# A change to a kernel

A Trainium2 kernel in raw Bass. Each change is traced through the code before it is run; then its result is given, and at the end why.

## The inputs

From the reference program:

~~~python
kernel_name = 'mk_xattn_ffn_d1_seqx_r4_0d354f'
~~~

The reference program's inputs, by name, type and shape:

~~~text
x: float32 [4, 512, 256]
ctx_1024: float32 [4, 512, 256]
mask_Bx1x1xS2_ff0: float32 [4, 1, 1, 512]
L0_xattn_W_Q: float32 [16, 256, 64]
L0_xattn_W_K: float32 [16, 256, 64]
L0_xattn_W_V: float32 [16, 256, 64]
L0_xattn_W_O: float32 [16, 64, 256]
L0_xattn_b_Q: float32 [16, 64]
L0_xattn_b_K: float32 [16, 64]
L0_xattn_b_V: float32 [16, 64]
L0_xattn_b_O: float32 [256]
L0_ffn_shared_w1: float32 [512, 256]
L0_ffn_shared_w2: float32 [256, 512]
L0_ffn_expert_w1: float32 [8, 512, 256]
L0_ffn_expert_w2: float32 [8, 256, 512]
L0_ffn_router_w: float32 [8, 256]
L0_ffn_ln_gamma: float32 [256]
L0_ffn_ln_beta: float32 [256]
~~~

## The kernel

This version passes the check below. Parts that the changes do not touch are left out, as marked.

~~~python
from contextlib import ExitStack
import concourse.bass as bass
from concourse import mybir
F32 = mybir.dt.float32
F32R = mybir.dt.float32r
U32 = mybir.dt.uint32
I32 = mybir.dt.int32
ALU = mybir.AluOpType
ACT = mybir.ActivationFunctionType
AX = mybir.AxisListType
P = 128
B, S, D = 4, 512, 256
T = B * S
NT = T // P
# ... lines 15 to 20 left out
NE = 8
# ... lines 22 to 44 left out
def attention_seen_keys(nc, x, ctx_t, mask, wkqv, bkq_d, ident_d, zt, xh, xl, lowest, future):
    ctx = ExitStack()
    with ctx:
        def sb(name, shape, dt=F32):
            return ctx.enter_context(nc.sbuf_tensor(name, shape, dt))
        def sem(name):
            return ctx.enter_context(nc.semaphore(name))
# ... lines 52 to 85 left out
        s_const = sem("s_const")
        s_xin = [sem(f"s_xin{b}") for b in range(B)]
        s_mask, s_fut, s_low, s_tile = sem("s_mask"), sem("s_fut"), sem("s_low"), sem("s_tile")
        s_cin = [sem(f"s_cin{k}") for k in range(2)]
        s_zero, s_gp, s_tab, passed = sem("s_zero"), sem("s_gp"), sem("s_tab"), sem("passed")
        s_bn, s_agg, s_ve, s_rstd, s_xn = (sem(n) for n in ("s_bn", "s_agg", "s_ve", "s_rstd", "s_xn"))
        s_xt, s_xh, s_xl, s_chi, s_clo = (sem(n) for n in ("s_xt", "s_xh", "s_xl", "s_chi", "s_clo"))
        s_wkq, s_wv, s_skq, s_sv = (sem(n) for n in ("s_wkq", "s_wv", "s_skq", "s_sv"))
        s_proj, s_hi, s_lo = sem("s_proj"), sem("s_hi"), sem("s_lo")
        s_sc, s_dg, s_max, s_nm, s_exp, s_rc, s_nrm = (sem(n) for n in ("s_sc", "s_dg", "s_max", "s_nm", "s_exp", "s_rc", "s_nrm"))
        s_t, s_ph, s_pl, s_z, s_zc, s_za = (sem(n) for n in ("s_t", "s_ph", "s_pl", "s_z", "s_zc", "s_za"))
        s_zo = [sem("s_zo0"), sem("s_zo1")]
# ... lines 98 to 167 left out
        def _(pool):
# ... lines 169 to 212 left out
            for i in range(QT):
                pool.wait_ge(s_tile, i + 1)
                dg = madd[:, :, S_OFF[i] + P * i:S_OFF[i] + P * (i + 1)]
                pool.tensor_tensor(dg, dg, ignore[:].rearrange("p (o n) -> p o n", o=1).to_broadcast([P, B, P]), ALU.add).then_inc(s_tab, 1)
# ... lines 217 to 394 left out
        def _(dve):
# ... lines 396 to 399 left out
            def moments(b):
# ... lines 401 to 407 left out
                dve.tensor_scalar(var_eps[:, b % 2], mv[:, b % 2, :, 1], EPS, None, ALU.add).then_inc(s_ve, 1)
# ... lines 409 to 432 left out
            dve.tensor_scalar(future[:, :, 0:QT - 1], tilemax[:, :, 1:QT], IGNORE, W8, ALU.add, ALU.mult).then_inc(s_fut, 1)
            dve.wait_ge(s_tab, B)
            seen2 = seen[:].rearrange("p (a c) -> p a c", a=1).to_broadcast([P, 2, P])
            def low(turn, which, u, last_turn):
# ... lines 437 to 439 left out
                if which == K_:
                    dve.scalar_tensor_tensor(out=kl[:, u % 2, :], in0=src, scalar=bkq[:, K_:K_ + 1],
                                             in1=kh[:, u % 2, :].bitcast(F32), op0=ALU.add, op1=ALU.subtract).then_inc(s_lo, 1)
                elif which == Q_:
                    for s in range(2):
                        rows = slice(s * DH, (s + 1) * DH)
                        dve.scalar_tensor_tensor(out=ql[rows, u % 2, s, :], in0=src[rows, :], scalar=bkq[rows, Q_:Q_ + 1],
                                                 in1=qh[rows, u % 2, s, :].bitcast(F32), op0=ALU.add,
# ... lines 448 to 451 left out
            def hide_future(turn, n, part):
# ... lines 453 to 455 left out
                else:
                    dg = sps[:, 1:3, :].rearrange("p a c -> p (a c)")[:, 256:256 + 640 + P]
                    dg = bass.AP(dg.tensor, dg.offset, [list(dg.ap[0]), [640, 2], [1, P]])
                dve.tensor_tensor(dg, dg, seen2, ALU.mult).then_inc(s_dg, 1)
            def masked_max(turn, n):
# ... lines 461 to 463 left out
                for i in range(QT):
                    bank, col = SB_[i]
                    dve.tensor_tensor_reduce(out=sc[:, n % NSB, S_OFF[i]:S_OFF[i] + S_W[i]],
                                             in0=sps[:, bank, col:col + S_W[i]],
                                             in1=madd[:, u, S_OFF[i]:S_OFF[i] + S_W[i]],
                                             scale=1.0, scalar=-3.0e38, op0=ALU.add, op1=ALU.max,
# ... lines 470 to 485 left out
            def z_add(turn, n):
# ... lines 487 to 489 left out
                dve.tensor_tensor(zz[rows, u % 2, :], zps[DH:P, :], zz[rows, u % 2, :], ALU.add).then_inc(s_za, 1)
# ... lines 491 to 512 left out
def attention_all_keys(nc, ap, zt, xh, xl, lowest, future):
    ctx = ExitStack()
    with ctx:
        def sb(name, shape, dt=F32):
            return ctx.enter_context(nc.sbuf_tensor(name, shape, dt))
        def sem(name):
            return ctx.enter_context(nc.semaphore(name))
# ... lines 520 to 541 left out
        a_in, a_gp, a_near, a_count, a_again, passed = (sem(n) for n in (
            "a_in", "a_gp", "a_near", "a_count", "a_again", "a_passed"))
        a_ld, a_kqv, a_copy, a_vt, a_sc, a_vec, a_nm, a_exp, a_p, a_pt, a_ptc, a_z, a_out = (sem(n) for n in (
# ... lines 545 to 619 left out
        def _(dve):
            dve.memset(ones[:], 1.0).then_inc(a_near, 1)
            dve.scalar_tensor_tensor(out=near[:], in0=lowest[:], scalar=-W8 * FAR_BELOW, in1=future[:],
                                     op0=ALU.add, op1=ALU.is_lt).then_inc(a_near, 1)
            dve.wait_ge(a_near, 2)
            dve.tensor_reduce(nears[:], near[:].rearrange("p b i -> p (b i)"), AX.X, ALU.add).then_inc(a_near, 1)
# ... lines 626 to 631 left out
            def turn(hp, b, at):
# ... lines 633 to 640 left out
                link(dve.tensor_scalar(later[:], mask[:], IGNORE, W8, ALU.add, ALU.mult))
                dve.wait_ge(a_kqv, at(a_kqv, 1))
                for which in (0, 1):
                    dve.tensor_scalar(kqv[:, which, :], pps[:, which, :], bias[:, bass.ds(hp, 1), which], None, ALU.add).then_inc(a_copy, 1)
# ... lines 645 to 647 left out
                for g, (s, i) in enumerate(UNITS):
                    diag = slice(i * P, (i + 1) * P)
                    dve.wait_ge(a_sc, at(a_sc, g + 1))
                    if i:
                        link(dve.tensor_tensor(sc[:, 0:i * P], sps[:, 0:i * P], past[:, 0:i * P], ALU.add))
                    link(dve.tensor_tensor(sc[:, diag], sps[:, diag], seen[:], ALU.mult))
                    link(dve.tensor_tensor(sc[:, diag], sc[:, diag], ignore[:], ALU.add))
                    link(dve.tensor_tensor(sc[:, diag], sc[:, diag], past[:, diag], ALU.add))
# ... lines 656 to 668 left out
NB = NT + NE - 1
NA = NT + NB
NS = NT // 2
def feed_forward(nc, ap, zt, rows_in, rows_out, out):
    with ExitStack() as ctx:
        def sb(name, shape, dt=F32):
            return ctx.enter_context(nc.sbuf_tensor(name, shape, dt))
        keep = {
            "x2": sb("x2", [P, NT, D]),
            "h": sb("h", [P, NT, D]),
            "slot": sb("slot", [P, NT], U32),
            "prob": sb("prob", [P, NT]),
# ... lines 681 to 689 left out
        run_experts(nc, rows_in, rows_out, out, **keep)
def route(nc, ap, zt, rows_in, x2, h, slot, prob, expert, six, ident, t1, t2, s1, s2):
    ctx = ExitStack()
    with ctx:
        def sb(name, shape, dt=F32):
            return ctx.enter_context(nc.sbuf_tensor(name, shape, dt))
        def sem(name):
            return ctx.enter_context(nc.semaphore(name))
# ... lines 698 to 714 left out
        before = sb("before", [P, P])
# ... lines 716 to 719 left out
        hot = sb("hot", [P, NT, NE])
        count = sb("count", [P, 2, NT, NE])
        filled = sb("filled", [P, NE, NT])
        ends = sb("ends", [P, 2, NE])
        first = sb("first", [P, NE])
        pos = sb("pos", [P, NT, NE])
        fslot = sb("fslot", [P, NT])
        ended = sb("ended", [P, NB, NE])
        ends_before = sb("ends_before", [P, NB])
# ... lines 729 to 738 left out
        cps = last_ps[:, 256:512].rearrange("p (a t e) -> p a t e", a=2, t=NT)
        r_in, r_gp, r_x, r_bv, r_bo, passed, r_fill = (sem(n) for n in (
            "r_in", "r_gp", "r_x", "r_bv", "r_bo", "r_passed", "r_fill"))
        r_in2, r_x2 = sem("r_in2"), sem("r_x2")
        r_z = [sem("r_z0"), sem("r_z1")]
        r_w = [sem(f"r_w{k}") for k in range(3)]
        r_abs, r_add, r_sum, r_size, r_big, r_t, r_t2 = (sem(n) for n in (
            "r_abs", "r_add", "r_sum", "r_size", "r_big", "r_t", "r_t2"))
        r_o, r_res, r_dve, r_link, r_ve, r_pow, r_n2, r_hg, r_h, r_ht, r_hc, r_log, r_e, r_ez = (sem(n) for n in (
            "r_o", "r_res", "r_dve", "r_link", "r_ve", "r_pow", "r_n2", "r_hg", "r_h", "r_ht", "r_hc", "r_log", "r_e", "r_ez"))
        r_hot, r_cnt, r_tail, r_rows, r_hx = sem("r_hot"), sem("r_cnt"), sem("r_tail"), sem("r_rows"), sem("r_hx")
# ... lines 750 to 767 left out
        def _(sp):
# ... lines 769 to 779 left out
            sp.dma_start(x2[:, 0:QT], xv[:, 0:QT]).then_inc(r_x, 16)
# ... lines 781 to 783 left out
            sp.dma_start(x2[:, QT:], xv[:, QT:]).then_inc(r_x2, 16)
            turns(sp, turn)
            sp.wait_ge(r_gp, 1)
            sp.dma_start(rows_in[NS * P:(NS + NB) * P].rearrange("(n p) d -> p n d", p=P),
                         zero[:].rearrange("p (o d) -> p o d", o=1).to_broadcast([P, NB, D])).then_inc(r_fill, 16)
            sp.wait_ge(r_fill, 16)
        @block.gpsimd
        def _(pool):
# ... lines 792 to 807 left out
            def scale_shift(b):
# ... lines 809 to 813 left out
                pool.tensor_tensor(hx[:], hb, rows[:, 2:3, :].to_broadcast([P, QT, D]), ALU.add).then_inc(r_h, 1)
            def size_sums(b, k):
# ... lines 816 to 819 left out
                pool.tensor_tensor(wsum[:, k, 0:F], a1[:, 0], a1[:, 1], ALU.add).then_inc(r_add, 1)
                pool.tensor_tensor(wsum[:, k, F:], a2[:, 0], a2[:, 1], ALU.add).then_inc(r_add, 1)
                for j in range(2, FT):
                    wait_alone(pool, r_add, at(b, r_add, 4 * k + j), passed)
                    pool.tensor_tensor(wsum[:, k, F:], wsum[:, k, F:], a2[:, j], ALU.add).then_inc(r_add, 1)
            def less(b, k):
                wait_alone(pool, r_big, at(b, r_big, 4 * k + 4), passed)
                e = bass.ds(b * WK + k, 1)
# ... lines 828 to 906 left out
        def _(act):
# ... lines 908 to 911 left out
            def router_in(b, loop_half=False):
# ... lines 913 to 917 left out
                at_row = b * S if loop_half else (NB * P + b * S)
                act.dma_start(rows_in[bass.ds(at_row, S)].rearrange("(t p) d -> p t d", p=P),
# ... lines 920 to 938 left out
        def _(dve):
# ... lines 940 to 942 left out
            dve.tensor_tensor(rows[:, 0, :], rows[:, 0, :], wps[:, 1, 0:D], ALU.add).then_inc(r_bv, 1)
            def tile(v, b, t):
                return v[:, bass.ds(b * QT + t, 1), :].rearrange("p o d -> p (o d)")
            def residual(b, t):
                dve.wait_ge(r_o, at(b, r_o, t + 1))
                dve.tensor_tensor(tile(x2, b, t), ops[:, bank(t), 0:D], tile(x2, b, t), ALU.add).then_inc(r_res, 1)
            def norms(b):
                wait_alone(dve, r_res, at(b, r_res, QT), passed)
                for t in range(QT):
                    dve.bn_stats(stats[:, t, :], tile(x2, b, t)).then_inc(r_dve, 1)
# ... lines 953 to 956 left out
                dve.tensor_scalar(ve[:], mv[:, :, 1], 1.0 + EPS, EPS * EPS, ALU.mult, ALU.add).then_inc(r_ve, 1)
                dve.wait_ge(r_pow, at(b, r_pow, 1))
                for t in range(QT):
                    last = dve.tensor_scalar(tile(h, b, t), tile(x2, b, t), mv[:, t, 0:1], rstd[:, t:t + 1], ALU.subtract, ALU.mult)
                last.then_inc(r_n2, 1)
            def weights(b, k):
                e = bass.ds(b * WK + k, 1)
# ... lines 964 to 977 left out
            def softmax(b):
# ... lines 979 to 993 left out
                link(dve.tensor_reduce(es, e, AX.X, ALU.add))
# ... lines 995 to 997 left out
                link(dve.scalar_tensor_tensor(out=cand, in0=below, scalar=float(NE), in1=iota, op0=ALU.mult, op1=ALU.add))
# ... lines 999 to 1002 left out
                weights(b, 0)
                residual(b + 1, 0)
                weights(b, 1)
                residual(b + 1, 1)
                residual(b + 1, 2)
                weights(b, 2)
                residual(b + 1, 3)
                norms(b + 1)
                softmax(b)
            dve.wait_ge(r_x, 16)
            for t in range(QT):
                residual(0, t)
            norms(0)
            dve.wait_ge(r_x2, 16)
            turns(dve, turn)
            softmax(B - 1)
            dve.wait_ge(r_cnt, 1)
            done = [0]
            def link(ins):
                done[0] += 1
                ins.then_inc(r_tail, 1)
                dve.wait_ge(r_tail, done[0])
            rank, total = cps[:, 0], cps[:, 1]
            link(dve.tensor_copy(count[:, 0], total))
            src, dst = 0, 1
            for k in (1, 2, 4, 8):
                link(dve.tensor_copy(count[:, dst, 0:k], count[:, src, 0:k]))
                link(dve.tensor_tensor(count[:, dst, k:], count[:, src, k:], count[:, src, 0:NT - k], ALU.add))
                src, dst = dst, src
            counts = count[:, src, NT - 1, :]
            link(dve.scalar_tensor_tensor(out=filled[:], in0=numbers[:, 0:NT].rearrange("p (o n) -> p o n", o=1).to_broadcast([P, NE, NT]),
                                          scalar=float(P), in1=counts.rearrange("p (n o) -> p n o", o=1).to_broadcast([P, NE, NT]),
                                          op0=ALU.mult, op1=ALU.is_lt))
            link(dve.tensor_reduce(first[:], filled[:], AX.X, ALU.add))
            link(dve.tensor_copy(ends[:, 0], first[:]))
            a, z = 0, 1
            for k in (1, 2, 4):
                link(dve.tensor_copy(ends[:, z, 0:k], ends[:, a, 0:k]))
                link(dve.tensor_tensor(ends[:, z, k:], ends[:, a, k:], ends[:, a, 0:NE - k], ALU.add))
                a, z = z, a
            end = ends[:, a].rearrange("p (o n) -> p o n", o=1)
            link(dve.tensor_tensor(first[:], ends[:, a], first[:], ALU.subtract))
            link(dve.tensor_tensor(pos[:], count[:, src], total, ALU.subtract))
            link(dve.tensor_tensor(pos[:], pos[:], rank, ALU.add))
            link(dve.scalar_tensor_tensor(out=pos[:], in0=first[:].rearrange("p (o n) -> p o n", o=1).to_broadcast([P, NT, NE]),
                                          scalar=float(P), in1=pos[:], op0=ALU.mult, op1=ALU.add))
            link(dve.tensor_tensor(pos[:], pos[:], hot[:], ALU.mult))
            link(dve.tensor_reduce(fslot[:], pos[:], AX.X, ALU.add))
            link(dve.tensor_scalar(slot[:], fslot[:], float(NS * P), None, ALU.add))
            link(dve.tensor_tensor(ended[:], numbers[:, 0:NB].rearrange("p (n o) -> p n o", o=1).to_broadcast([P, NB, NE]),
                                   end.to_broadcast([P, NB, NE]), ALU.is_ge))
            link(dve.tensor_reduce(ends_before[:], ended[:], AX.X, ALU.add))
            link(dve.tensor_scalar(fexp[:], numbers[:], 0.0, None, ALU.mult))
            link(dve.tensor_scalar(fexp[:, NS:NS + NB], ends_before[:], 1.0, float(NE), ALU.add, ALU.min))
            link(dve.tensor_copy(expert[:], fexp[:]))
            link(dve.scalar_tensor_tensor(out=two[:], in0=fexp[:, 1:], scalar=16.0, in1=fexp[:, 0:NA - 1], op0=ALU.mult, op1=ALU.add))
            link(dve.scalar_tensor_tensor(out=rest[:], in0=two[:, 4:], scalar=256.0, in1=two[:, 2:NA - 3], op0=ALU.mult, op1=ALU.add))
            link(dve.scalar_tensor_tensor(out=six[:], in0=rest[:], scalar=256.0, in1=two[:, 0:NA - 5], op0=ALU.mult, op1=ALU.add))
            assert done[0] == TAIL, done[0]
TAIL = 33
def run_experts(nc, rows_in, rows_out, out, x2, h, slot, prob, expert, six, ident, t1, t2, s1, s2):
    ctx = ExitStack()
    with ctx:
        def sb(name, shape, dt=F32):
            return ctx.enter_context(nc.sbuf_tensor(name, shape, dt))
        def ps(name):
            return ctx.enter_context(nc.psum_tensor(name, [P, 2, 512], F32))
        def sem(name):
            return ctx.enter_context(nc.semaphore(name))
        hb = sb("hb", [P, 2, D])
        hh, hl = sb("hh", [P, 2, KT, P], F32R), sb("hl", [P, 2, KT, P], F32R)
        zf = sb("zf", [P, 2, F])
        gf = sb("gf", [P, 2, F])
        gh, gl = sb("gh", [P, 2, FT, P], F32R), sb("gl", [P, 2, FT, P], F32R)
        yb = sb("yb", [P, 2, D])
        ysh = sb("ysh", [P, NT, D])
        yrt = sb("yrt", [P, NT, D])
        hps, fps, gps, yps = ps("hps3"), ps("fps"), ps("gps"), ps("yps")
        f_ld = [sem("f_ld0"), sem("f_ld1")]
        f_st = [sem("f_st0"), sem("f_st1")]
        f_ht, f_hh, f_hl, f_f, f_z, f_silu, f_gt, f_gh, f_gl, f_y, f_yb, passed = (sem(n) for n in (
            "f_ht", "f_hh", "f_hl", "f_f", "f_z", "f_silu", "f_gt", "f_gh", "f_gl", "f_y", "f_yb", "f_passed"))
        f_sh = [sem(f"f_sh{k}") for k in range(NS + 1)]
        f_rt, f_sct = sem("f_rt"), sem("f_sct")
        f_mid, f_sum, f_out = sem("f_mid"), sem("f_sum"), sem("f_out")
        UN = 4
        LEAD = range(-4, NS - 3)
        BODY = (NA - 2 - LEAD.stop) // UN
        assert LEAD.stop + UN * BODY == NA - 2
        def after(eng, s, n):
            j, m = n
            if not isinstance(j, int) or UN * j + m >= 0:
                eng.wait_ge(s, j * UN + (m + 1))
        def after_dma(eng, s, n):
            j, m = n
            if not isinstance(j, int) or UN * j + m >= 0:
                eng.wait_ge(s[m % 2], j * (16 * UN // 2) + 16 * (m // 2 + 1))
        def there(n):
            j, m = n
            return not isinstance(j, int) or 0 <= UN * j + m < NA
        def number(n):
            return n[0] * UN + n[1]
        def schedule(eng, step, with_experts=False):
            def one(n):
                return eng.value_load(expert[0:1, bass.ds(number(n), 1)], min_val=0, max_val=NE)
            def at(m):
                return (lambda k: (0, m + k),) + ((one,) if with_experts else ())
            for m in LEAD:
                step(*at(m))
            with eng.Fori(0, BODY) as j:
                found = ()
                if with_experts:
                    w = eng.value_load(six[0:1, bass.ds(j * UN + LEAD.stop - 1, 1)], min_val=0, max_val=NE * 0x111111)
                    found = (lambda n: ((w >> 4 * (n[1] - LEAD.stop + 1)) & 15).with_bounds(min_val=0, max_val=NE),)
                for m in range(LEAD.stop, LEAD.stop + UN):
                    step(lambda k, m=m: (j, m + k), *found)
            for m in (NA - 2, NA - 1, NA):
                step(*at(m))
# ... lines 1121 to 1135 stand in the diff
                    sp.dma_start(hb[:, n[1] % 2], rows_in.rearrange("(n p) d -> n p d", p=P)[number(n)]).then_inc(f_ld[n[1] % 2], 16)
            for m in LEAD:
                step(lambda k, m=m: (0, m + k))
            with sp.Fori(0, BODY - 1) as j:
                for m in range(LEAD.stop, LEAD.stop + UN):
# ... lines 1141 to 1150 stand in the diff
                sp.dma_start(ysh[:, t], sh[:, n]).then_inc(f_sh[t - NS + 1], 16)
            for t in range(NT):
                sp.wait_ge(f_sum, t + 1)
                sp.dma_start(out.rearrange("(t p) d -> t p d", p=P)[t], x2[:, t, :]).then_inc(f_out, 16)
            sp.wait_ge(f_out, 16 * NT)
        @block.gpsimd
# ... lines 1157 to 1168 stand in the diff
                n = i(2)
                if there(n):
                    k = n[1] % 2
                    after_dma(pe, f_ld, n)
                    after(pe, f_hl, i(0))
                    for kt in range(KT):
                        last = pe.transpose(hps[:, k, kt * P:(kt + 1) * P], hb[:, k, kt * P:(kt + 1) * P], ident[:])
                    last.then_inc(f_ht, 1)
                n = i(1)
                if there(n):
                    k = n[1] % 2
                    e = block_expert(n)
                    after(pe, f_hl, n)
                    after(pe, f_z, i(-1))
                    parts = [(v, kt) for kt in range(KT) for v in (hh, hl)]
                    for v, kt in parts:
                        last = pe.matmul(fps[:, k, :], v[:, k, kt, :], t1[:, bass.ds(e, 1), kt, :].rearrange("p o n -> p (o n)"),
                                         start=((v, kt) == parts[0]), stop=((v, kt) == parts[-1]))
                    last.then_inc(f_f, 1)
                n = i(0)
                if there(n):
                    k = n[1] % 2
                    after(pe, f_silu, n)
                    after(pe, f_gl, i(-2))
                    for j in range(FT):
                        last = pe.transpose(gps[:, k, j * P:(j + 1) * P], gf[:, k, j * P:(j + 1) * P], ident[:])
                    last.then_inc(f_gt, 1)
                n = i(-1)
                if there(n):
                    k = n[1] % 2
                    e = block_expert(n)
                    after(pe, f_gl, n)
                    after(pe, f_yb, i(-3))
                    parts = [(v, j) for j in range(FT) for v in (gh, gl)]
                    for v, j in parts:
                        last = pe.matmul(yps[:, k, 0:D], v[:, k, j, :], t2[:, bass.ds(e, 1), j, :].rearrange("p o n -> p (o n)"),
                                         start=((v, j) == parts[0]), stop=((v, j) == parts[-1]))
                    last.then_inc(f_y, 1)
            schedule(pe, step, True)
        @block.scalar
        def _(act):
            def step(i):
                n = i(2)
                if there(n):
                    k = n[1] % 2
                    after(act, f_ht, n)
                    after(act, f_f, i(0))
                    act.activation(hh[:, k].rearrange("p t n -> p (t n)"), hps[:, k, 0:D], ACT.Copy).then_inc(f_hh, 1)
                n = i(0)
                if there(n):
                    k = n[1] % 2
                    after(act, f_gt, n)
                    after(act, f_y, i(-2))
                    act.activation(gh[:, k].rearrange("p t n -> p (t n)"), gps[:, k, :], ACT.Copy).then_inc(f_gh, 1)
                n = i(1)
                if there(n):
                    k = n[1] % 2
                    after(act, f_z, n)
                    after(act, f_gt, i(-1))
                    act.activation(gf[:, k], zf[:, k], ACT.Silu).then_inc(f_silu, 1)
            schedule(act, step)
        @block.vector
        def _(dve):
            def step(i, block_expert):
                n = i(2)
                if there(n):
                    k = n[1] % 2
                    after(dve, f_hh, n)
                    dve.tensor_tensor(hl[:, k].rearrange("p t n -> p (t n)"), hps[:, k, 0:D],
                                      hh[:, k].bitcast(F32).rearrange("p t n -> p (t n)"), ALU.subtract).then_inc(f_hl, 1)
                n = i(1)
                if there(n):
                    k = n[1] % 2
                    e = block_expert(n)
                    after(dve, f_f, n)
                    after(dve, f_silu, i(-1))
                    dve.tensor_tensor(zf[:, k], fps[:, k, :], s1[:, bass.ds(e, 1), :].rearrange("p o n -> p (o n)"), ALU.mult).then_inc(f_z, 1)
                n = i(0)
                if there(n):
                    k = n[1] % 2
                    after(dve, f_gh, n)
                    dve.tensor_tensor(gl[:, k].rearrange("p t n -> p (t n)"), gps[:, k, :],
                                      gh[:, k].bitcast(F32).rearrange("p t n -> p (t n)"), ALU.subtract).then_inc(f_gl, 1)
                n = i(-1)
                if there(n):
                    k = n[1] % 2
                    e = block_expert(n)
                    after(dve, f_y, n)
                    after_dma(dve, f_st, i(-3))
                    dve.tensor_tensor(yb[:, k], yps[:, k, 0:D], s2[:, bass.ds(e, 1), :].rearrange("p o n -> p (o n)"), ALU.mult).then_inc(f_yb, 1)
            schedule(dve, step, True)
            dve.wait_ge(f_rt, 16 * NT)
            for t in range(NT):
                if t < NS:
                    dve.wait_ge(f_mid, 1)
                else:
                    dve.wait_ge(f_sh[t - NS + 1], 16)
                    dve.tensor_tensor(x2[:, t, :], x2[:, t, :], ysh[:, t], ALU.add).then_inc(f_mid, 1)
                    dve.wait_ge(f_mid, t - NS + 2)
                dve.scalar_tensor_tensor(out=x2[:, t, :], in0=yrt[:, t], scalar=prob[:, t:t + 1], in1=x2[:, t, :],
                                         op0=ALU.mult, op1=ALU.add).then_inc(f_sum, 1)
def kernel(**inputs):
    import numpy as _np
    import concourse.bacc as _bacc
    from concourse import mybir as _mybir
    from concourse.bass_utils import run_bass_kernel_spmd as _run
    a = {k: _np.asarray(v) for k, v in inputs.items()}
    c = _np.ascontiguousarray
    wkqv = _np.stack([a[f"L0_xattn_W_{n}"] for n in "KQV"])
    wkqv = wkqv.reshape(3, HP, 2, KT, P, DH).transpose(1, 4, 0, 3, 2, 5)
    bkq = _np.stack([a[f"L0_xattn_b_{n}"] for n in "KQ"]).reshape(2, HP, P).transpose(2, 1, 0)
    ffn = "L0_ffn_"
    w1 = _np.concatenate([a[ffn + "shared_w1"][None], a[ffn + "expert_w1"]]).reshape(NE + 1, F, KT, P).transpose(0, 3, 2, 1)
    w2 = _np.concatenate([a[ffn + "shared_w2"][None], a[ffn + "expert_w2"]]).reshape(NE + 1, D, FT, P).transpose(0, 3, 2, 1)
    arrays = {
        "x": c(a["x"].reshape(T, D)),
        "ctx_t": c(a["ctx_1024"].reshape(T, KT, P).transpose(2, 1, 0)),
        "mask": c(_np.broadcast_to(a["mask_Bx1x1xS2_ff0"].reshape(B, 1, S), (B, P, S))),
        "wkqv": c(wkqv.reshape(HP, P, 3, KT, P)),
        "bkq": c(bkq),
        "bv": c(a["L0_xattn_b_V"].reshape(HP, P).T),
        "ident": _np.eye(P, dtype=_np.float32),
        "wo": c(a["L0_xattn_W_O"].reshape(HP, P, D).transpose(1, 0, 2)),
        "rows": c(_np.broadcast_to(_np.stack([a["L0_xattn_b_O"], a[ffn + "ln_gamma"], a[ffn + "ln_beta"]]), (P, 3, D))),
        "w": c(_np.concatenate([w1.reshape(NE + 1, P, KT * F), w2.reshape(NE + 1, P, FT * D)], axis=2)),
        "wr": c(a[ffn + "router_w"].reshape(NE, KT, P).transpose(2, 1, 0)),
    }
    nc = _bacc.Bacc("TRN2", target_bir_lowering=False, num_devices=1)
    ap = {n: nc.dram_tensor(f"in_{n}", v.shape, _mybir.dt.from_np(v.dtype), kind="ExternalInput").ap() for n, v in arrays.items()}
    out = nc.dram_tensor("out", (T, D), _mybir.dt.float32, kind="ExternalOutput").ap()
    zt = nc.dram_tensor("zt", (HP, P, T), _mybir.dt.float32, kind="Internal").ap()
    attention(nc, ap, zt)
    rows_in, rows_out = (nc.dram_tensor(n, (NA * P, D), _mybir.dt.float32, kind="Internal").ap() for n in ("rows_in", "rows_out"))
    feed_forward(nc, ap, zt, rows_in, rows_out, out)
    r = _run(nc, [{f"in_{n}": v for n, v in arrays.items()}], core_ids=[0])
    return _np.asarray(r.results[0]["out"]).reshape(B, S, D)
~~~

## The check

Each version is built for the chip and then run in the instruction-level simulator with its race detector on. The run must end, and the outputs must be finite and agree with the reference within bounds. A version can fail by a data race, a semaphore race, a deadlock, NaN or inf, wrong values, a read of memory that it has not written, or a refusal by the build. The simulator fills memory that was never written with NaN and refuses most reads of bytes that still belong to an earlier tile.

## Change 1, to the kernel above

~~~diff
--- before.py
+++ after.py
@@ -1121,15 +1121,22 @@
         block = ctx.enter_context(nc.Block())
         @block.sync
         def _(sp):
+            sh = rows_out.rearrange("(t p) d -> p t d", p=P)
             def store(n):
                 after(sp, f_yb, n)
                 sp.dma_start(rows_out.rearrange("(n p) d -> n p d", p=P)[number(n)], yb[:, n[1] % 2]).then_inc(f_st[n[1] % 2], 16)
+            def fetch_first_half():
+                for n in (NS - 2, NS - 1):
+                    sp.wait_ge(f_st[n % 2], 16 * (n // 2 + 1))
+                sp.dma_start(ysh[:, 0:NS], sh[:, 0:NS]).then_inc(f_sh[0], 16)
             def step(i):
                 n = i(-2)
                 if there(n):
                     store(n)
                 n = i(4)
                 if there(n):
+                    if isinstance(n[0], int) and n[1] == NS + UN * BODY - 1:
+                        fetch_first_half()
                     if isinstance(n[0], int) and n[1] == NS:
                         sp.wait_ge(f_sct, 16 * NT)
                     after(sp, f_ht, i(2))
@@ -1141,10 +1148,6 @@
                     step(lambda k, m=m: (j, m + k))
             for m in range(LEAD.stop + UN * (BODY - 1), NA + 2):
                 step(lambda k, m=m: (0, m + k))
-            sh = rows_out.rearrange("(t p) d -> p t d", p=P)
-            for n in (NS - 2, NS - 1):
-                sp.wait_ge(f_st[n % 2], 16 * (n // 2 + 1))
-            sp.dma_start(ysh[:, 0:NS], sh[:, 0:NS]).then_inc(f_sh[0], 16)
             for t in range(NS, NT):
                 n = NB + t
                 sp.wait_ge(f_st[n % 2], 16 * (n // 2 + 1))
@@ -1157,12 +1160,12 @@
         def _(pool):
             for t in range(NT):
                 pool.indirect_dma_start(rows_in, bass.IndirectOffsetOnAxis(ap=slot[:, t:t + 1], axis=0), h[:, t, :], None).then_inc(f_sct, 16)
+            pool.wait_ge(f_sh[0], 16)
+            pool.tensor_tensor(x2[:, 0:NS], x2[:, 0:NS], ysh[:, 0:NS], ALU.add).then_inc(f_mid, 1)
             for n in (NS + NB - 2, NS + NB - 1):
                 pool.wait_ge(f_st[n % 2], 16 * (n // 2 + 1))
             for t in range(NT):
                 pool.indirect_dma_start(yrt[:, t, :], None, rows_out[0:(NS + NB) * P], bass.IndirectOffsetOnAxis(ap=slot[:, t:t + 1], axis=0)).then_inc(f_rt, 16)
-            pool.wait_ge(f_sh[0], 16)
-            pool.tensor_tensor(x2[:, 0:NS], x2[:, 0:NS], ysh[:, 0:NS], ALU.add).then_inc(f_mid, 1)
         @block.tensor
         def _(pe):
             def step(i, block_expert):
~~~

### Trace

1. The diff, in order.
 - SP, first hunk: `sh` is defined earlier. A new `fetch_first_half()` holds two `f_st` waits and the DMA `ysh[:, 0:NS] <- sh[:, 0:NS]` with `f_sh[0]` +16. `step` calls it inside `there(n)` for `n = i(4)` when `n[1] == NS + UN * BODY - 1`.
 - SP, second hunk: the unconditional copy of the same waits and DMA after the tail loop is removed.
 - Pool: `wait_ge(f_sh[0], 16)` and the add into `x2[:, 0:NS]` with `f_mid` +1 move ahead of the `f_st` waits and the 16 gathers into `yrt`.

2. Constants. `T` = 4*512 = 2048, so `NT` = 16. `NB` = 16+8-1 = 23, `NA` = 39, `NS` = 8. `LEAD` = range(-4, 5), so `LEAD.stop` = 5. `BODY` = (39-2-5)//4 = 8, and the assert 5+32 == 37 holds.

3. The trigger value is `NS + UN * BODY - 1` = 8+32-1 = 39. On which SP step is `i(4)` equal to that?
 - Lead loop, m = -4..4: `n[1]` runs 0..8 with `n[0]` = 0. At m = 4, `n[1]` = 8 = `NS`, and the `f_sct` wait fires. 39 does not occur.
 - `Fori(0, 7)`, m = 5..8: `n[1]` is 9..12 and `n[0]` is the loop register, so `isinstance(n[0], int)` is false. The number 39 does not occur there either.
 - Tail, m in range(5+28, 41) = 33..40: `n[1]` = 37, 38, 39, 40 and so on up to 44. At m = 35, `n` = (0, 39).

4. Is the body reached at m = 35? The new test is nested under `if there(n):`, and `there` returns `0 <= UN * j + m < NA`, which is 0 <= 39 < 39: false. At m = 33 and m = 34, `there` holds, but `n[1]` is 37 and 38, and neither equals 39. So `fetch_first_half()` is never called at build time, and its DMA is never emitted.

5. Does anything else raise `f_sh[0]`? The remaining SP loop, `for t in range(NS, NT)`, increments `f_sh[t - NS + 1]`, which covers indices 1..8. The old unconditional DMA, the one incrementer of index 0, is deleted by the second hunk. `f_sh` is created in `run_experts` and no other printed line uses index 0 except Pool's wait. Its count stays at 0.

6. Pool's stream is 16 scatters (`f_sct` reaching 256), then `pool.wait_ge(f_sh[0], 16)`. With the count at 0 that wait never passes. The add, the `f_mid` increment, the two `f_st` waits and all 16 gathers sit behind it in the same stream, so `f_rt` stays at 0.

7. The effect on the others:
 - The scatters precede the stuck wait, so SP's `f_sct` wait of 256 at n = 8 can be met. The expert pipeline of PE, ACT and DVE can run through block 38, with its stores on `f_st`.
 - DVE then reaches `dve.wait_ge(f_rt, 16 * NT)`, which needs 256 and sees 0.
 - SP issues its eight `ysh` loads, then stops at `sp.wait_ge(f_sum, 1)`, which only DVE's final loop increments.
 - Pool, DVE and SP are all stopped, and no engine left can move them.

8. Could another fault be met earlier? Pool would read `ysh[:, 0:NS]`, which nobody writes now, but the wait stands in front of that read, so it never executes. The DVE access to `x2` is likewise behind `f_rt` and `f_mid`. The stores and loads in the pipeline keep the waits they had: `after(sp, f_ht, i(2))`, `after(sp, f_yb, n)` and `after_dma`. The Pool scatters are unchanged.

9. Operand legality of the moved add: all three operands, `x2[:, 0:NS]` twice and `ysh[:, 0:NS]`, are SBUF fp32 of shape [128, 8, 256], and Pool touches no PSUM. The build has nothing to refuse there. `sh` is defined before the closure uses it, and no allocation grows.

10. Weighing: the single finding is certain on every schedule. The call is guarded by an index of 39 inside a bound that admits at most 38, so the fetch disappears and Pool waits on a semaphore with no incrementer. No race or unwritten read comes ahead of it. The forecast is a hang, with Pool at `f_sh[0]`, DVE at `f_rt` and SP at `f_sum`.

Verdict before the run: it deadlocks (chance of passing: 2 in 100).

### Result

The version deadlocked.

~~~text
DeadlockException: Deadlock detected!
simulate(): machine quiescent with 6 timeline(s) still parked — deadlock:
  The program has branches, so an instruction said to be still to come may never run.
  Core 0: PL is stuck at I-4911 (TensorTensor, kernel.py:1164): f_sh0 (Sem222) is 0 and must be >= 16. Nothing found on this core adds to it.
  Core 0: DVE is stuck at I-6369 (EventSemaphore, just before kernel.py:1271): f_rt (Sem231) is 0 and must be >= 256. PL I-4916 (DMACopy, kernel.py:1168) would add 16, but comes 3 instructions after I-4911, where PL is stuck; 15 more instructions would add to it.
  Core 0: SP is stuck at I-4828 (DMACopy, kernel.py:1157): f_sum (Sem234) is 0 and must be >= 1. DVE I-6370 (TensorScalarPtr, kernel.py:1271) would add 1, but comes 1 instruction after I-6369, where DVE is stuck; 15 more instructions would add to it.
  Core 0: PE is stuck at I-6425 (EventSemaphore, just after kernel.py:1207): barrier_Pool_Activation_PE_DVE_SP_release (Sem97) is 0 and must be >= 1. PL I-6432 (EventSemaphore) would add 4, but comes 37 instructions after I-4911, where PL is stuck.
  Core 0: ACT is stuck at I-6423 (EventSemaphore, just after kernel.py:1225): barrier_Pool_Activation_PE_DVE_SP_release (Sem97) is 0 and must be >= 1. PL I-6432 (EventSemaphore) would add 4, but comes 37 instructions after I-4911, where PL is stuck.
~~~

## Trying a fix

Steps 3 to 6 found this fault. Pool's TensorTensor needs `f_sh0` at 16 and nothing adds to it; DVE's `f_rt` at 0 of 256 and SP's `f_sum` at 0 follow. The trigger must name an emitted load: 38, the last `there` admits, keeps the early fetch.

~~~diff
--- before.py
+++ after.py
@@ -1136,5 +1136,5 @@
                 n = i(4)
                 if there(n):
-                    if isinstance(n[0], int) and n[1] == NS + UN * BODY - 1:
+                    if isinstance(n[0], int) and n[1] == NS + UN * BODY - 2:
                         fetch_first_half()
                     if isinstance(n[0], int) and n[1] == NS:
~~~

The tail step m = 34 has n = (0, 38), so the fetch is emitted once. Its two waits need 64 each, for stores 6 and 7, issued long before. Later increments of `f_st` are ordered behind those counts, because DVE waits for store n - 2 before it writes `yb` for n. Pool's add touches `x2` before DVE, which still waits on `f_mid`. No space changes. The remaining risk is an ordering in left-out lines. Chance of passing: 93 in 100.

The patched version passed the check.

The pass confirms that one emitted fetch closes the fault and that no second fault lay behind it in this check; the patched version was not run on a chip. The patch cures the fault: SP now issues the DMA that Pool waits for. It gives up no part of the change, as the fetch still comes inside the tail and Pool's add stays ahead of the gathers. The trigger need not name an emitted load, as the try put it: keeping 39 but moving the test out from under `if there(n):` would also emit the fetch once, at m = 35 (not run).

## Why change 1 failed

The deciding rule comes from code and message: a wait needs an increment that exists in the emitted program, and a call under a build-time test emits nothing when the test never holds. Before the change the fetch stood after the tail loop, under no test on a step index, so its increment was always emitted.

A chip would hang too (not run): the wait is in the program, and the Trainium skill's page on debugging hangs lists unsatisfiable semaphore waits as a cause of hangs.

The trace in hindsight. The forecast of the trace was right. Step 4 decided it, by setting the trigger index against the bound in `there`; step 5 then showed that index 0 of `f_sh` has no other incrementer. The result confirms the chain in steps 6 and 7, and it bears out step 8, since no race or unwritten read was reported first. The patched version changes the trigger index alone and passes, which ties the hang to that index.

To carry over. When a one-time DMA moves under a build-time test on a step index, evaluate the test together with every enclosing guard for each int index traced, and confirm that the semaphore it raises still has an incrementer.
